# Tail of the DLRM tower kernel: split last gather group, split last Gram transpose, new PSUM home for the last pair chunks, reordered final layers

A Trainium2 kernel in raw Bass, reviewed for correctness before it was run.

## The reference

~~~python
import numpy as np
import jax
import jax.numpy as jnp
def _softmax(x, axis=-1):
    return jax.nn.softmax(x, axis=axis)
def _gelu(x):
    return jax.nn.gelu(x, approximate=True)
def _silu(x):
    return jax.nn.silu(x)
def _sigmoid(x):
    return jax.nn.sigmoid(x)
def _layernorm(x, axis=-1, eps=1e-05):
    m = jnp.mean(x, axis=axis, keepdims=True)
    v = jnp.var(x, axis=axis, keepdims=True)
    return (x - m) / jnp.sqrt(v + eps)
def _scatter_add(tgt, idx, src, axis=0):
    return tgt.at[idx].add(src)
def _segment_sum(src, seg, n):
    return jax.ops.segment_sum(src, seg, n)
kernel_name = 'mk_dlrm_tower_d1_rec_r8_26dd7d'
def setup_inputs(seed: int=0):
    np.random.seed(seed)
    _w = jnp.asarray
    def _rec_inputs():
        import jax
        import jax.numpy as jnp
        _tk = jax.random.key(seed)
        ids = jnp.stack([jax.random.randint(jax.random.fold_in(_tk, 200 + f), (512,), 0, v, jnp.int32) for f, v in enumerate([1250, 1250, 12500, 1000, 1000, 1250, 125000, 1250, 1000, 1250, 1000, 1000, 1250, 12500, 1000, 1250, 12500, 1000, 12500, 1000, 1000, 12500, 12500, 12500, 1000, 1000])], axis=1)
        tbl_0 = 0.05 * jax.random.normal(jax.random.fold_in(_tk, 500 + 0), (1250, 128), jnp.float32)
        tbl_1 = 0.05 * jax.random.normal(jax.random.fold_in(_tk, 500 + 1), (1250, 128), jnp.float32)
        tbl_2 = 0.05 * jax.random.normal(jax.random.fold_in(_tk, 500 + 2), (12500, 128), jnp.float32)
        tbl_3 = 0.05 * jax.random.normal(jax.random.fold_in(_tk, 500 + 3), (1000, 128), jnp.float32)
        tbl_4 = 0.05 * jax.random.normal(jax.random.fold_in(_tk, 500 + 4), (1000, 128), jnp.float32)
        tbl_5 = 0.05 * jax.random.normal(jax.random.fold_in(_tk, 500 + 5), (1250, 128), jnp.float32)
        tbl_6 = 0.05 * jax.random.normal(jax.random.fold_in(_tk, 500 + 6), (125000, 128), jnp.float32)
        tbl_7 = 0.05 * jax.random.normal(jax.random.fold_in(_tk, 500 + 7), (1250, 128), jnp.float32)
        tbl_8 = 0.05 * jax.random.normal(jax.random.fold_in(_tk, 500 + 8), (1000, 128), jnp.float32)
        tbl_9 = 0.05 * jax.random.normal(jax.random.fold_in(_tk, 500 + 9), (1250, 128), jnp.float32)
        tbl_10 = 0.05 * jax.random.normal(jax.random.fold_in(_tk, 500 + 10), (1000, 128), jnp.float32)
        tbl_11 = 0.05 * jax.random.normal(jax.random.fold_in(_tk, 500 + 11), (1000, 128), jnp.float32)
        tbl_12 = 0.05 * jax.random.normal(jax.random.fold_in(_tk, 500 + 12), (1250, 128), jnp.float32)
        tbl_13 = 0.05 * jax.random.normal(jax.random.fold_in(_tk, 500 + 13), (12500, 128), jnp.float32)
        tbl_14 = 0.05 * jax.random.normal(jax.random.fold_in(_tk, 500 + 14), (1000, 128), jnp.float32)
        tbl_15 = 0.05 * jax.random.normal(jax.random.fold_in(_tk, 500 + 15), (1250, 128), jnp.float32)
        tbl_16 = 0.05 * jax.random.normal(jax.random.fold_in(_tk, 500 + 16), (12500, 128), jnp.float32)
        tbl_17 = 0.05 * jax.random.normal(jax.random.fold_in(_tk, 500 + 17), (1000, 128), jnp.float32)
        tbl_18 = 0.05 * jax.random.normal(jax.random.fold_in(_tk, 500 + 18), (12500, 128), jnp.float32)
        tbl_19 = 0.05 * jax.random.normal(jax.random.fold_in(_tk, 500 + 19), (1000, 128), jnp.float32)
        tbl_20 = 0.05 * jax.random.normal(jax.random.fold_in(_tk, 500 + 20), (1000, 128), jnp.float32)
        tbl_21 = 0.05 * jax.random.normal(jax.random.fold_in(_tk, 500 + 21), (12500, 128), jnp.float32)
        tbl_22 = 0.05 * jax.random.normal(jax.random.fold_in(_tk, 500 + 22), (12500, 128), jnp.float32)
        tbl_23 = 0.05 * jax.random.normal(jax.random.fold_in(_tk, 500 + 23), (12500, 128), jnp.float32)
        tbl_24 = 0.05 * jax.random.normal(jax.random.fold_in(_tk, 500 + 24), (1000, 128), jnp.float32)
        tbl_25 = 0.05 * jax.random.normal(jax.random.fold_in(_tk, 500 + 25), (1000, 128), jnp.float32)
        _rk = jax.random.fold_in(_tk, 7)
        r_dense_features = -0.000520686 + 1.00062 * jax.random.normal(jax.random.fold_in(_rk, 101), (512, 128), jnp.float32)
        W_top1 = 0.0405887 * jax.random.normal(jax.random.fold_in(_tk, 801), (607, 512), jnp.float32)
        W_top2 = 0.0441942 * jax.random.normal(jax.random.fold_in(_tk, 802), (512, 256), jnp.float32)
        W_top3 = 0.0625 * jax.random.normal(jax.random.fold_in(_tk, 803), (256, 1), jnp.float32)
        b_top1 = jnp.zeros((512,), jnp.float32)
        b_top2 = jnp.zeros((256,), jnp.float32)
        return (r_dense_features, ids, tbl_0, tbl_1, tbl_2, tbl_3, tbl_4, tbl_5, tbl_6, tbl_7, tbl_8, tbl_9, tbl_10, tbl_11, tbl_12, tbl_13, tbl_14, tbl_15, tbl_16, tbl_17, tbl_18, tbl_19, tbl_20, tbl_21, tbl_22, tbl_23, tbl_24, tbl_25, W_top1, b_top1, W_top2, b_top2, W_top3)
    r_dense_features, ids, tbl_0, tbl_1, tbl_2, tbl_3, tbl_4, tbl_5, tbl_6, tbl_7, tbl_8, tbl_9, tbl_10, tbl_11, tbl_12, tbl_13, tbl_14, tbl_15, tbl_16, tbl_17, tbl_18, tbl_19, tbl_20, tbl_21, tbl_22, tbl_23, tbl_24, tbl_25, W_top1, b_top1, W_top2, b_top2, W_top3 = _rec_inputs()
    def _L0_rec_setup():
        import jax, jax.numpy as jnp
        import numpy as np
        F = 26
        N = F + 1
        _TRIU_I, _TRIU_J = np.triu_indices(N, k=1)
        key = jax.random.key(seed)
        k1, k2 = jax.random.split(key)
        B, D = (2048, 128)
        dense_features = jax.random.normal(k1, (B, D), dtype=jnp.float32)
        sparse_features = jax.random.normal(k2, (B, F, D), dtype=jnp.float32)
        return {'dense_features': dense_features, 'sparse_features': sparse_features}
    _L0_rec_all = _L0_rec_setup()
    _L0_rec_in = {k: v for k, v in _L0_rec_all.items() if k in ()}
    del _L0_rec_all
    return {'r_dense_features': r_dense_features, 'ids': ids, 'tbl_0': tbl_0, 'tbl_1': tbl_1, 'tbl_2': tbl_2, 'tbl_3': tbl_3, 'tbl_4': tbl_4, 'tbl_5': tbl_5, 'tbl_6': tbl_6, 'tbl_7': tbl_7, 'tbl_8': tbl_8, 'tbl_9': tbl_9, 'tbl_10': tbl_10, 'tbl_11': tbl_11, 'tbl_12': tbl_12, 'tbl_13': tbl_13, 'tbl_14': tbl_14, 'tbl_15': tbl_15, 'tbl_16': tbl_16, 'tbl_17': tbl_17, 'tbl_18': tbl_18, 'tbl_19': tbl_19, 'tbl_20': tbl_20, 'tbl_21': tbl_21, 'tbl_22': tbl_22, 'tbl_23': tbl_23, 'tbl_24': tbl_24, 'tbl_25': tbl_25, 'W_top1': W_top1, 'b_top1': b_top1, 'W_top2': W_top2, 'b_top2': b_top2, 'W_top3': W_top3}
def reference(r_dense_features, ids, tbl_0, tbl_1, tbl_2, tbl_3, tbl_4, tbl_5, tbl_6, tbl_7, tbl_8, tbl_9, tbl_10, tbl_11, tbl_12, tbl_13, tbl_14, tbl_15, tbl_16, tbl_17, tbl_18, tbl_19, tbl_20, tbl_21, tbl_22, tbl_23, tbl_24, tbl_25, W_top1, b_top1, W_top2, b_top2, W_top3):
    import jax
    import jax.numpy as jnp
    def _L0_rec_ref(dense_features, sparse_features):
        import jax, jax.numpy as jnp
        import numpy as np
        F = 26
        N = F + 1
        _TRIU_I, _TRIU_J = np.triu_indices(N, k=1)
        combined = jnp.concatenate([dense_features[:, None, :], sparse_features], axis=1)
        interactions = jnp.einsum('bnd,bmd->bnm', combined, combined)
        interactions_flat = interactions[:, _TRIU_I, _TRIU_J]
        return jnp.concatenate([dense_features, interactions_flat], axis=1)
    e = jnp.stack([tbl_0[ids[:, 0]], tbl_1[ids[:, 1]], tbl_2[ids[:, 2]], tbl_3[ids[:, 3]], tbl_4[ids[:, 4]], tbl_5[ids[:, 5]], tbl_6[ids[:, 6]], tbl_7[ids[:, 7]], tbl_8[ids[:, 8]], tbl_9[ids[:, 9]], tbl_10[ids[:, 10]], tbl_11[ids[:, 11]], tbl_12[ids[:, 12]], tbl_13[ids[:, 13]], tbl_14[ids[:, 14]], tbl_15[ids[:, 15]], tbl_16[ids[:, 16]], tbl_17[ids[:, 17]], tbl_18[ids[:, 18]], tbl_19[ids[:, 19]], tbl_20[ids[:, 20]], tbl_21[ids[:, 21]], tbl_22[ids[:, 22]], tbl_23[ids[:, 23]], tbl_24[ids[:, 24]], tbl_25[ids[:, 25]]], axis=1)
    z = _L0_rec_ref(r_dense_features, e)
    z = z.reshape(z.shape[0], -1)
    h = jnp.concatenate([z, r_dense_features], axis=1)
    h = jnp.maximum(h @ W_top1 + b_top1, 0.0)
    h = jnp.maximum(h @ W_top2 + b_top2, 0.0)
    y = h @ W_top3
    return y
_drawn_inputs = setup_inputs
def setup_inputs(seed=0):
    import zlib
    import numpy as np
    out = dict(_drawn_inputs(seed))
    spreads = {'b_top1': (0.0, 0.1), 'b_top2': (0.0, 0.1)}
    factors = {}
    for name, (base, spread) in spreads.items():
        noise = np.random.default_rng([zlib.crc32(name.encode()), seed]).standard_normal(out[name].shape)
        drawn = base * np.exp(spread * noise) if base else spread * noise
        out[name] = jnp.asarray(drawn.astype(out[name].dtype))
    for name, factor in factors.items():
        out[name] = (out[name] * factor).astype(out[name].dtype)
    return out
~~~

## The kernel before

This version passed the check below.

~~~python
from contextlib import ExitStack
import numpy as np
import concourse.bass as bass
from concourse import mybir
ALU = mybir.AluOpType
ACT = mybir.ActivationFunctionType
F32 = mybir.dt.float32
F32R = mybir.dt.float32r
BF16 = mybir.dt.bfloat16
I32 = mybir.dt.int32
I16 = mybir.dt.int16
P = 128
B = 512
D = 128
F = 26
N = F + 1
NPAD = 32
RUN = 2
TILES = B // P
BANK = 512
H1, H2 = 512, 256
M1, M2 = H1 // P, H2 // P
ONEHOT_TABLES = [4, 10, 11, 17, 19, 20, 24, 25, 3, 8, 14]
VP = 125
CHUNKS = [8] * 11
CH = max(CHUNKS)
SIZES = sorted(set(CHUNKS))
FIRST_COLUMN = {c: sum(x + 1 for x in SIZES if x < c) for c in SIZES}
ROW_COLUMNS = sum(c + 1 for c in SIZES)
UNITS = [[0], [1], [2, 3], [4, 5], [6, 7], [8, 9], [10]]
UNIT_OF = [u for u, members in enumerate(UNITS) for _ in members]
COMPARED = [CHUNKS[members[0]] - 1 for members in UNITS]
BEFORE_UNIT = [sum(COMPARED[:u]) for u in range(len(UNITS))]
UNIT_RING = 2
IDROW_RING = 3
SLOTS = max(CHUNKS[members[0]] * len(members) for members in UNITS)
assert sum(UNITS, []) == list(range(len(CHUNKS))) and all(len({CHUNKS[h] for h in m}) == 1 for m in UNITS)
LOW_BEFORE = []
_owed = []
for _u, _members in enumerate(UNITS):
    _end = COMPARED[_u]
    _first_pair = UNITS.index(next(m for m in UNITS if len(m) > 1))
    _places = {_c: [(h, half) for h in _owed] for half, _c in enumerate((0, 1) if _u == _first_pair + 1 else (3, 4))}
    for _c, half in ((4 if _u == _first_pair else _end, 0), (_end, 1)):
        _places[_c] = _places.get(_c, []) + [(_members[0], half)]
    LOW_BEFORE.append(_places)
    _owed = _members[1:]
LOW_AT_END = [(h, half) for h in _owed for half in range(2)]
VP_A = VP // 16 * 16
NOH = len(ONEHOT_TABLES)
TABLE_RING = 4
WORK_RING = 2
ROWS_RING = 2
HALF = B // 2
LOOKUPS = [(h, 0, B) for h in range(NOH - 2)]
LOOKUPS += [(h, a, a + HALF) for a in (0, HALF) for h in (NOH - 2, NOH - 1)]
FIRST_HALF_UP_TO = NOH
GATHERED = [f for f in range(F) if f not in ONEHOT_TABLES]
ORDER = [0] + [f + 1 for f in ONEHOT_TABLES] + [f + 1 for f in GATHERED]
FIRST_GATHERED = 1 + NOH
GROUP_SIZES = [4, 4, 4, 3]
GROUP_STARTS = [sum(GROUP_SIZES[:i]) for i in range(len(GROUP_SIZES))]
GROUPS = [(t, i, k) for t in range(TILES) for i, k in zip(GROUP_STARTS, GROUP_SIZES)]
assert sum(GROUP_SIZES) == len(GATHERED)
AFTER_LOOKUP = [[], [], [], [0], [1], [2], [3], [4], [5], [6], [7]]
LOOKED_UP_BESIDE = sum(len(gs) for gs in AFTER_LOOKUP)
assert sum(AFTER_LOOKUP, []) == list(range(LOOKED_UP_BESIDE)) and len(AFTER_LOOKUP) == FIRST_HALF_UP_TO
GROUPS_UP_TO = [sum(t <= tile for t, _, _ in GROUPS) for tile in range(TILES)]
WARM_UP = 13
GATHERS_PER_LOOKUP = 3
GATHERS_AHEAD = 6
GATHERS_PER_QUARTER = 2
WITH_QUARTERS_FROM = 38
HIGH, LOW = PARTS = range(2)
ROUNDED_IN_HALVES = 2
def rounded(h, half):
    return h + 1 + min(h, ROUNDED_IN_HALVES) + (half if h < ROUNDED_IN_HALVES else 0)
TRI = 3
TRIANGLE = []
_at = 0
for _i in range(0, N, TRI):
    TRIANGLE.append((_i, N - 1 - _i, _at))
    _at += TRI * (N - 1 - _i)
ZC = -(-_at // P)
ZUSED = _at
CHUNK_ENDS = [min(r for r, (_, n, at) in enumerate(TRIANGLE) if at + TRI * n >= min((c + 1) * P, ZUSED)) for c in range(ZC)]
QUARTERS = 4
SPQ = NPAD // QUARTERS
def packed_w1(w1):
    first_row = [D + sum(N - 1 - a for a in range(i)) for i in range(N)]
    packed = np.zeros((ZC * P, H1), w1.dtype)
    for i, length, at in TRIANGLE:
        for u in range(TRI):
            for k, other in enumerate(ORDER[i + u + 1:]):
                low, high = sorted((ORDER[i + u], other))
                packed[at + u * length + k] = w1[first_row[low] + high - low - 1]
    chunks = list(packed.reshape(ZC, P, H1)) + [w1[0:D], w1[w1.shape[0] - D:]]
    return np.ascontiguousarray(np.stack(chunks, axis=1))
def build(nc, dense_by_column, ids, ids_by_table, tables, w1, w2, columns, identity, out):
    with ExitStack() as ctx:
        def sb(name, shape, dt):
            return ctx.enter_context(nc.sbuf_tensor(name, shape, dt))
        def sem(name):
            return ctx.enter_context(nc.semaphore(name))
        ident_sb = sb("ident_sb", [P, P], F32)
        row_id = sb("row_id", [P, ROW_COLUMNS], F32)
        distance = sb("distance", [VP, 2, B], F32)
        first_abs = sb("first_abs", [P, 1], F32)
        ident = ident_sb[:, :]
        zeros = sb("zeros", [P, BANK], BF16)
        ids_sb = sb("ids_sb", [P, TILES, F], I32)
        dense_sb = sb("dense_sb", [D, B], F32)
        rows_sb = sb("rows_sb", [P, ROWS_RING, len(GATHERED), D], F32)
        xt = sb("xt", [P, B // RUN, N, RUN], F32)
        table_sb = sb("table_sb", [P, TABLE_RING, CH * D], F32)
        parts_sb = [sb(f"part{i}_sb", [VP, WORK_RING, CH * D], F32R) for i in PARTS]
        idrow = sb("idrow", [P, IDROW_RING, 2, B], I16)
        onehot = sb("onehot", [VP, UNIT_RING, SLOTS, B], F32R)
        zz = table_sb[:, 0, 0:(N + 1) * NPAD].rearrange("p (m n) -> p m n", n=NPAD)
        z = sb("z", [P, ZC * P], F32)
        zt = table_sb[:, 1, 0:2 * ZC * P].rearrange("p (t c b) -> p t c b", t=2, c=ZC)
        h1 = table_sb[:, 2, 0:2 * H1].rearrange("p (t m b) -> p t m b", t=2, m=M1)
        h2 = table_sb[:, 3, 0:TILES * H2].rearrange("p (t m b) -> p t m b", t=TILES, m=M2)
        w1_sb = sb("w1_sb", [P, ZC + 2, H1], F32)
        w1d = sb("w1d", [P, H1], F32)
        w2_sb = sb("w2_sb", [P, M1, H2], F32)
        columns_sb = sb("columns_sb", [P, M1 + 2 * M2], F32)
        b1_sb = columns_sb[:, 0:M1]
        b2_sb = columns_sb[:, M1:M1 + M2]
        w3_sb = columns_sb[:, M1 + M2:M1 + 2 * M2]
        y_sb = sb("y_sb", [P, P], F32)
        def bank(name, banks=1):
            return ctx.enter_context(nc.psum_tensor(name, [P, banks, BANK], F32))
        ps_a = bank("ps_a", 2)
        ps_rows = bank("ps_rows", 2)
        ps_gram = bank("ps_gram", 2)
        ps_z = bank("ps_z")
        ps_h2 = bank("ps_h2")
        SPB = NPAD // 2
        ids_landed = sem("ids_landed")
        ident_landed = sem("ident_landed")
        row_id_ready = sem("row_id_ready")
        dense_landed = sem("dense_landed")
        w1_landed = sem("w1_landed")
        layers_landed = sem("layers_landed")
        idrow_landed = [sem(f"idrow_landed{i}") for i in range(IDROW_RING)]
        table_landed = [sem(f"table_landed{i}") for i in range(TABLE_RING)]
        group_landed = [sem(f"group_landed{g}") for g in range(len(GROUPS))]
        zeros_ready = sem("zeros_ready")
        gram_zeroed = sem("gram_zeroed")
        w1d_summed = sem("w1d_summed")
        onehot_ready = sem("onehot_ready")
        last_onehot_ready = sem("last_onehot_ready")
        dense_copied = sem("dense_copied")
        distance_ready = sem("distance_ready")
        part_ready = [sem(f"part{i}_ready") for i in PARTS]
        lookup_done = sem("lookup_done")
        lookup_copied = sem("lookup_copied")
        group_turned = sem("group_turned")
        group_copied = sem("group_copied")
        quarter_done = sem("quarter_done")
        blocks_turned = sem("blocks_turned")
        triangle_packed = sem("triangle_packed")
        z_turned = sem("z_turned")
        z_copied = sem("z_copied")
        last_packed = sem("last_packed")
        last_turned = sem("last_turned")
        last_copied = sem("last_copied")
        h1_done = sem("h1_done")
        h1_low_ready = sem("h1_low_ready")
        h1_high_ready = sem("h1_high_ready")
        h2_done = sem("h2_done")
        h2_ready = sem("h2_ready")
        y_done = sem("y_done")
        y_copied = sem("y_copied")
        stored = sem("stored")
        def unit_onehot(u, c):
            members = UNITS[u]
            chunks = CHUNKS[members[0]]
            slots = onehot[:, u % UNIT_RING, 0:len(members) * chunks, :]
            return slots.rearrange("p (i c) b -> p i c b", c=chunks)[:, :, c, :]
        def diagonal(i, length):
            flat, step = zz[:, :, :].rearrange("p m n -> p (m n)"), NPAD + 1
            first = i * step + 1
            return flat[:, first:first + TRI * step].rearrange("p (r l) -> p r l", r=TRI)[:, :, 0:length]
        def h1_block(t, m):
            return ps_a[:, m // 2, (m % 2) * P:(m % 2 + 1) * P]
        def h2_block(t, m):
            if t == TILES - 1:
                return ps_rows[:, m, 0:P]
            return ps_h2[:, 0, m * P:(m + 1) * P]
        def last_z(c):
            return ps_gram[:, c - 1, 0:P] if c else ps_z[:, 0, 0:P]
        def y_row(t):
            return ps_h2[NPAD * t:NPAD * t + 1, 0, H2:H2 + P]
        def load_ids(queue, u):
            first, n = UNITS[u][0], len(UNITS[u])
            queue.dma_start(idrow[:, u % IDROW_RING, 0:n, :], ids_by_table[:, first:first + n, :]) \
                 .then_inc(idrow_landed[u % IDROW_RING], 16)
        def load_first_table(queue, a, b):
            n = CHUNKS[0] * D
            rows = tables[ONEHOT_TABLES[0]].rearrange("(p c) d -> p (c d)", c=CHUNKS[0])
            queue.dma_start(table_sb[a:b, 0, 0:n], rows[a:b, :]).then_inc(table_landed[0], 16)
        block = ctx.enter_context(nc.Block())
        @block.sync
        def _(sp):
            def load_table(h):
                s, f = h % TABLE_RING, ONEHOT_TABLES[h]
                u = UNIT_OF[h]
                if h == UNITS[u][0]:
                    if u >= IDROW_RING:
                        sp.wait_ge(onehot_ready, BEFORE_UNIT[u - IDROW_RING] + COMPARED[u - IDROW_RING])
                        sp.wait_ge(distance_ready, u - IDROW_RING + 1)
                    load_ids(sp, u)
                if h >= TABLE_RING:
                    sp.wait_ge(part_ready[LOW], 2 * (h - TABLE_RING + 1))
                n = CHUNKS[h] * D
                rows = tables[f].rearrange("(p c) d -> p (c d)", c=CHUNKS[h])
                sp.dma_start(table_sb[0:VP_A, s, 0:n], rows[0:VP_A, :]).then_inc(table_landed[s], 16)
                sp.dma_start(table_sb[VP_A:VP, s, 0:n], rows[VP_A:VP, :]).then_inc(table_landed[s], 16)
            sp.dma_start(ids_sb[:, :, :], ids).then_inc(ids_landed, 16)
            load_first_table(sp, 0, VP_A)
            sp.wait_ge(idrow_landed[0], 16)
            for h in range(1, TABLE_RING):
                load_table(h)
            sp.dma_start(dense_sb[:, :], dense_by_column).then_inc(dense_landed, 16)
            sp.dma_start(ident_sb[:, :], identity).then_inc(ident_landed, 16)
            for h in range(TABLE_RING, NOH):
                load_table(h)
            sp.dma_start(w1_sb[:, :, :], w1).then_inc(w1_landed, 16)
            sp.dma_start(w2_sb[:, :, :], w2).then_inc(layers_landed, 16)
            sp.dma_start(columns_sb[:, :], columns).then_inc(layers_landed, 16)
            sp.wait_ge(y_copied, TILES)
            sp.dma_start(out.rearrange("(t p) o -> t (o p)", p=P), y_sb[0:P:NPAD, :]).then_inc(stored, 16)
            sp.wait_ge(stored, 16)
        @block.gpsimd
        def _(pool):
            for c in SIZES:
                first = FIRST_COLUMN[c]
                pool.iota(row_id[:, first:first + c], [[1, c]], base=0, channel_multiplier=c,
                          allow_small_or_imprecise_dtypes=True).then_inc(row_id_ready, 1)
                pool.iota(row_id[:, first + c:first + c + 1], [[1, 1]], base=1 - c, channel_multiplier=-c,
                          allow_small_or_imprecise_dtypes=True).then_inc(row_id_ready, 1)
            pool.wait_ge(ids_landed, 16)
            for g, (t, first, n) in enumerate(GROUPS):
                if t >= ROWS_RING:
                    pool.wait_ge(group_turned, g - ROWS_RING * len(GROUP_SIZES) + 1)
                for k in range(first, first + n):
                    f = GATHERED[k]
                    issued = t * len(GATHERED) + k
                    if issued >= WITH_QUARTERS_FROM:
                        pool.wait_ge(quarter_done, (issued - WITH_QUARTERS_FROM) // GATHERS_PER_QUARTER + 2)
                    elif issued >= GATHERS_AHEAD and (issued - GATHERS_AHEAD) % GATHERS_PER_LOOKUP == 0:
                        lookups = (issued - GATHERS_AHEAD) // GATHERS_PER_LOOKUP + 1
                        pool.wait_ge(lookup_done, min(lookups, len(LOOKUPS)))
                    pool.indirect_dma_start(
                        rows_sb[:, t % ROWS_RING, k, :], None, tables[f],
                        bass.IndirectOffsetOnAxis(ids_sb[:, t, f:f + 1], 0),
                    ).then_inc(group_landed[g], 16)
        @block.tensor
        def _(pe):
            def lookup(i, quarters=range(4)):
                h, a, b = LOOKUPS[i]
                w, chunks, u = h % WORK_RING, CHUNKS[h], UNIT_OF[h]
                member = h - UNITS[u][0]
                if i >= 2 and 0 in quarters:
                    pe.wait_ge(lookup_copied, i - 1)
                for half in range(2):
                    for part in PARTS:
                        if 2 * half + part not in quarters:
                            continue
                        if part == HIGH:
                            pe.wait_ge(part_ready[HIGH], rounded(h, half))
                        else:
                            pe.wait_ge(part_ready[LOW], 2 * h + 1 + half)
                        for c in range(half * chunks // 2, (half + 1) * chunks // 2):
                            if part == HIGH and c < chunks - 1:
                                pe.wait_ge(onehot_ready, BEFORE_UNIT[u] + c + 1)
                            elif part == HIGH:
                                pe.wait_ge(last_onehot_ready, u + 1)
                            last = pe.matmul(ps_a[:, i % 2, a:b], parts_sb[part][:, w, c * D:(c + 1) * D],
                                             unit_onehot(u, c)[:, member, a:b], start=(part == HIGH and c == 0),
                                             stop=(part == LOW and c == chunks - 1))
                if 3 in quarters:
                    last.then_inc(lookup_done, 1)
            def turn_group(g):
                t, first, n = GROUPS[g]
                if g >= 2:
                    pe.wait_ge(group_copied, g - 1)
                if g == 0:
                    pe.wait_ge(ident_landed, 16)
                pe.wait_ge(group_landed[g], 16 * n)
                for slot in range(n):
                    last = pe.transpose(ps_rows[:, g % 2, slot * P:(slot + 1) * P],
                                        rows_sb[:, t % ROWS_RING, first + slot, :], ident)
                last.then_inc(group_turned, 1)
            def gram(t, quarter):
                half, first = divmod(quarter * SPQ, SPB)
                if quarter == 0:
                    pe.wait_ge(group_copied, GROUPS_UP_TO[t])
                    pe.wait_ge(lookup_copied, FIRST_HALF_UP_TO if t < TILES // 2 else len(LOOKUPS))
                    if t == 0:
                        pe.wait_ge(dense_copied, 1)
                        pe.wait_ge(gram_zeroed, 1)
                    else:
                        pe.wait_ge(blocks_turned, t)
                for s in range(first, first + SPQ):
                    for j in range(P // NPAD):
                        b = t * P + j * NPAD + half * SPB + s
                        x = xt[:, b // RUN, :, b % RUN]
                        last = pe.matmul(ps_gram[j * NPAD:j * NPAD + N, half, s * N:(s + 1) * N], x, x,
                                         start=True, stop=True)
                last.then_inc(quarter_done, 1)
            def turn_z(t):
                pe.wait_ge(triangle_packed, t + 1)
                if t:
                    pe.wait_ge(z_copied, t)
                for c in range(ZC):
                    last = pe.transpose(ps_z[:, 0, c * P:(c + 1) * P], z[:, c * P:(c + 1) * P], ident)
                last.then_inc(z_turned, 1)
            def turn_last_z(c):
                pe.wait_ge(last_packed, c + 1)
                if c == 0:
                    pe.wait_ge(z_copied, TILES - 1)
                pe.transpose(last_z(c), z[:, c * P:(c + 1) * P], ident).then_inc(last_turned, 1)
            def layer1_last_pairs(c):
                t = TILES - 1
                pe.wait_ge(last_copied, c + 1)
                for m in range(M1):
                    last = pe.matmul(h1_block(t, m), w1_sb[:, c, m * P:(m + 1) * P],
                                     zt[:, t % 2, c, :], start=False, stop=(c == ZC - 1), skip_group_check=True)
                    if c == ZC - 1 and m % 2:
                        last.then_inc(h1_done, 1)
            def layer1_dense(t, k):
                if k == 0 and t == 0:
                    pe.wait_ge(w1d_summed, 1)
                    pe.wait_ge(lookup_copied, len(LOOKUPS))
                if t:
                    pe.wait_ge(h1_high_ready if k else h1_low_ready, t)
                for m in range(2 * k, 2 * k + 2):
                    pe.matmul(h1_block(t, m), w1d[:, m * P:(m + 1) * P],
                              dense_sb[:, t * P:(t + 1) * P], start=(m % 2 == 0), stop=False, skip_group_check=True)
            def layer1_pairs(t, m):
                if m == 0:
                    if t == 0:
                        pe.wait_ge(w1_landed, 16)
                    pe.wait_ge(z_copied, t + 1)
                for c in range(ZC):
                    last = pe.matmul(h1_block(t, m), w1_sb[:, c, m * P:(m + 1) * P],
                                     zt[:, t % 2, c, :], start=False, stop=(c == ZC - 1), skip_group_check=True)
                if m % 2:
                    last.then_inc(h1_done, 1)
            def layer2(t, half):
                if half == 0:
                    pe.wait_ge(layers_landed, 32)
                    if t:
                        pe.wait_ge(h2_ready, M2 * t)
                pe.wait_ge(h1_high_ready if half else h1_low_ready, t + 1)
                for k in range(half * M1 // 2, (half + 1) * M1 // 2):
                    for m in range(M2):
                        last = pe.matmul(h2_block(t, m), w2_sb[:, k, m * P:(m + 1) * P], h1[:, t % 2, k, :],
                                         start=(k == 0 and m == 0), stop=(k == M1 - 1), skip_group_check=True)
                if half:
                    last.then_inc(h2_done, 1)
            def layer2_last():
                t = TILES - 1
                for half, ready in enumerate((h1_low_ready, h1_high_ready)):
                    pe.wait_ge(ready, t + 1)
                    for m in range(M2):
                        for k in range(half * M1 // 2, (half + 1) * M1 // 2):
                            last = pe.matmul(h2_block(t, m), w2_sb[:, k, m * P:(m + 1) * P], h1[:, t % 2, k, :],
                                             start=(k == 0), stop=(k == M1 - 1))
                        if half:
                            last.then_inc(h2_done, 1)
            def layer3(tiles):
                for k in range(M2):
                    if tiles[-1] == TILES - 1:
                        pe.wait_ge(h2_ready, M2 * (TILES - 1) + k + 1)
                    elif k == 0:
                        pe.wait_ge(h2_ready, M2 * (tiles[-1] + 1))
                    for t in tiles:
                        last = pe.matmul(y_row(t), w3_sb[:, k:k + 1], h2[:, t, k, :],
                                         start=(k == 0), stop=(k == M2 - 1))
                last.then_inc(y_done, 1)
            pe.wait_ge(zeros_ready, 1)
            for _ in range(WARM_UP):
                pe.matmul(ps_z[:, 0, :], zeros[:, 0:P], zeros[:, :], start=True, stop=True)
            for i in range(FIRST_HALF_UP_TO):
                lookup(i)
                for g in AFTER_LOOKUP[i]:
                    turn_group(g)
            lookup(FIRST_HALF_UP_TO, [0, 1])
            gram(0, 0)
            lookup(FIRST_HALF_UP_TO, [2, 3])
            gram(0, 1)
            lookup(FIRST_HALF_UP_TO + 1, [0, 1])
            gram(0, 2)
            gram(0, 3)
            lookup(FIRST_HALF_UP_TO + 1, [2, 3])
            turn_group(8)
            layer1_dense(0, 0)
            layer1_dense(0, 1)
            turn_z(0)
            turn_group(9)
            gram(1, 0)
            layer1_pairs(0, 0)
            layer1_pairs(0, 1)
            gram(1, 1)
            layer1_pairs(0, 2)
            layer1_pairs(0, 3)
            gram(1, 2)
            layer2(0, 0)
            gram(1, 3)
            turn_group(10)
            layer2(0, 1)
            layer1_dense(1, 0)
            turn_group(11)
            layer1_dense(1, 1)
            turn_z(1)
            gram(2, 0)
            layer1_pairs(1, 0)
            layer1_pairs(1, 1)
            gram(2, 1)
            layer1_pairs(1, 2)
            layer1_pairs(1, 3)
            gram(2, 2)
            layer2(1, 0)
            turn_group(12)
            gram(2, 3)
            layer2(1, 1)
            turn_group(13)
            layer1_dense(2, 0)
            layer1_dense(2, 1)
            turn_z(2)
            turn_group(14)
            for m in range(M1):
                layer1_pairs(2, m)
            layer2(2, 0)
            turn_group(15)
            layer1_dense(3, 0)
            gram(3, 0)
            gram(3, 1)
            layer1_dense(3, 1)
            gram(3, 2)
            gram(3, 3)
            layer2(2, 1)
            for c in range(ZC):
                turn_last_z(c)
            for c in range(ZC):
                layer1_last_pairs(c)
            layer3(range(TILES - 1))
            layer2_last()
            layer3([TILES - 1])
        @block.vector
        def _(dve):
            dve.memset(zeros[:, :], 0.0).then_inc(zeros_ready, 1)
            dve.memset(ps_gram[:, :, 0:SPB * N], 0.0).then_inc(gram_zeroed, 1)
            dve.wait_ge(row_id_ready, 2 * len(SIZES))
            def compare(u):
                members, w = UNITS[u], u % IDROW_RING
                n = len(members)
                dve.wait_ge(idrow_landed[w], 16 * (u // IDROW_RING + 1))
                if u >= UNIT_RING:
                    dve.wait_ge(lookup_done, UNITS[u - UNIT_RING][-1] + 1)
                first = FIRST_COLUMN[CHUNKS[members[0]]]
                for c in range(COMPARED[u]):
                    for h, half in LOW_BEFORE[u].get(c, []):
                        make_low(h, half)
                    dve.tensor_scalar(unit_onehot(u, c), idrow[0:VP, w, 0:n, :],
                                      row_id[0:VP, first + c:first + c + 1], None, ALU.is_equal).then_inc(onehot_ready, 1)
                for h, half in LOW_BEFORE[u].get(COMPARED[u], []):
                    make_low(h, half)
            def make_low(h, half):
                s, w, middle = h % TABLE_RING, h % WORK_RING, CHUNKS[h] // 2 * D
                columns = slice(middle, CHUNKS[h] * D) if half else slice(0, middle)
                dve.wait_ge(part_ready[HIGH], rounded(h, half))
                dve.tensor_tensor(parts_sb[LOW][:, w, columns], table_sb[0:VP, s, columns],
                                  parts_sb[HIGH][:, w, columns].bitcast(F32), ALU.subtract).then_inc(part_ready[LOW], 1)
            for u in range(len(UNITS)):
                compare(u)
            for h, half in LOW_AT_END:
                make_low(h, half)
            dve.wait_ge(part_ready[LOW], 2 * NOH)
            dve.memset(z[:, ZUSED:], 0.0)
            dve.wait_ge(w1_landed, 16)
            dve.tensor_tensor(w1d[:, :], w1_sb[:, ZC, :], w1_sb[:, ZC + 1, :], ALU.add).then_inc(w1d_summed, 1)
            def pack(t):
                dve.wait_ge(quarter_done, QUARTERS * (t + 1))
                if t:
                    dve.wait_ge(triangle_packed, t)
                blocks = ps_gram[:, :, 0:SPB * N].rearrange("p k (s m) -> p m k s", m=N)
                dve.transpose(zz[:, 0:N, :], blocks).then_inc(blocks_turned, 1)
                dve.wait_ge(blocks_turned, t + 1)
                if t:
                    dve.wait_ge(z_turned, t)
                for r, (i, length, at) in enumerate(TRIANGLE):
                    last = dve.tensor_copy(
                        z[:, at:at + TRI * length].rearrange("p (r l) -> p r l", r=TRI),
                        diagonal(i, length))
                    if t == TILES - 1 and r in CHUNK_ENDS:
                        last.then_inc(last_packed, 1)
                if t < TILES - 1:
                    last.then_inc(triangle_packed, 1)
            def relu1_high(t):
                dve.wait_ge(h1_done, 2 * (t + 1))
                if t == 0:
                    dve.wait_ge(layers_landed, 32)
                if t >= 2:
                    dve.wait_ge(h2_done, t - 1)
                for m in range(M1 // 2, M1):
                    last = dve.tensor_scalar(h1[:, t % 2, m, :], h1_block(t, m),
                                             b1_sb[:, m:m + 1], 0.0, ALU.add, ALU.max)
                last.then_inc(h1_high_ready, 1)
            pack(0)
            relu1_high(0)
            pack(1)
            relu1_high(1)
            pack(2)
            relu1_high(2)
            pack(3)
            relu1_high(3)
        @block.scalar
        def _(act):
            def round_table(h):
                s, w = h % TABLE_RING, h % WORK_RING
                act.wait_ge(table_landed[s], 32 * (h // TABLE_RING + 1))
                if h >= WORK_RING:
                    act.wait_ge(lookup_done, h - WORK_RING + 1)
                n = CHUNKS[h] * D
                for first, end in ((0, n // 2), (n // 2, n)) if h < ROUNDED_IN_HALVES else ((0, n),):
                    act.copy(parts_sb[HIGH][:, w, first:end], table_sb[0:VP, s, first:end]).then_inc(part_ready[HIGH], 1)
            def last_onehot(u):
                members, w = UNITS[u], u % IDROW_RING
                n, chunks = len(members), CHUNKS[members[0]]
                negated = FIRST_COLUMN[chunks] + chunks
                act.wait_ge(idrow_landed[w], 16 * (u // IDROW_RING + 1))
                if u:
                    act.wait_ge(last_onehot_ready, u)
                act.activation(distance[:, 0:n, :], idrow[0:VP, w, 0:n, :], ACT.Abs, bias=row_id[0:VP, negated:negated + 1]) \
                   .then_inc(distance_ready, 1)
                if u >= UNIT_RING:
                    act.wait_ge(lookup_done, UNITS[u - UNIT_RING][-1] + 1)
                act.wait_ge(distance_ready, u + 1)
                act.activation(unit_onehot(u, chunks - 1), distance[:, 0:n, :], ACT.Relu, bias=1.0, scale=-1.0) \
                   .then_inc(last_onehot_ready, 1)
            def copy_lookup(i):
                h, a, b = LOOKUPS[i]
                act.wait_ge(lookup_done, i + 1)
                act.copy(xt[:, a // RUN:b // RUN, 1 + h, :],
                         ps_a[:, i % 2, a:b].rearrange("p (q r) -> p q r", r=RUN)).then_inc(lookup_copied, 1)
            def copy_group(g):
                t, first, n = GROUPS[g]
                slots = slice(FIRST_GATHERED + first, FIRST_GATHERED + first + n)
                act.wait_ge(group_turned, g + 1)
                act.copy(xt[:, t * P // RUN:(t + 1) * P // RUN, slots, :].rearrange("p q n r -> p n q r"),
                         ps_rows[:, g % 2, 0:n * P].rearrange("p (n q r) -> p n q r", n=n, r=RUN)).then_inc(group_copied, 1)
            def copy_z(t):
                act.wait_ge(z_turned, t + 1)
                if t >= 2:
                    act.wait_ge(h1_done, 2 * (t - 1))
                act.copy(zt[:, t % 2, :, :], ps_z[:, 0, 0:ZC * P].rearrange("p (c b) -> p c b", c=ZC)).then_inc(z_copied, 1)
            def copy_last_z(c):
                act.wait_ge(last_turned, c + 1)
                if c == 0:
                    act.wait_ge(h1_done, 2 * (TILES - 2))
                act.copy(zt[:, (TILES - 1) % 2, c, :], last_z(c)).then_inc(last_copied, 1)
            def relu1_low(t):
                act.wait_ge(h1_done, 2 * t + 1)
                if t == 0:
                    act.wait_ge(layers_landed, 32)
                if t >= 2:
                    act.wait_ge(h2_done, t - 1)
                for m in range(M1 // 2):
                    last = act.activation(h1[:, t % 2, m, :], h1_block(t, m), ACT.Relu, bias=b1_sb[:, m:m + 1])
                last.then_inc(h1_low_ready, 1)
            def relu2(t):
                for m in range(M2):
                    act.wait_ge(h2_done, t + 1 + (m if t == TILES - 1 else 0))
                    act.activation(h2[:, t, m, :], h2_block(t, m), ACT.Relu, bias=b2_sb[:, m:m + 1]) \
                       .then_inc(h2_ready, 1)
            def copy_y(t):
                act.wait_ge(y_done, 2 if t == TILES - 1 else 1)
                act.copy(y_sb[NPAD * t:NPAD * t + 1, :], y_row(t)).then_inc(y_copied, 1)
            load_ids(act, 0)
            load_first_table(act, VP_A, VP)
            act.wait_ge(zeros_ready, 1)
            act.activation(first_abs[:, :], zeros[:, 0:1], ACT.Abs)
            act.wait_ge(row_id_ready, 2 * len(SIZES))
            last_onehot(0)
            for h in range(WORK_RING):
                round_table(h)
            last_onehot(1)
            for h in range(FIRST_HALF_UP_TO):
                copy_lookup(h)
                if h + WORK_RING < NOH:
                    round_table(h + WORK_RING)
                u = UNIT_OF[h]
                if h == UNITS[u][-1] and u + UNIT_RING < len(UNITS):
                    last_onehot(u + UNIT_RING)
                if h == WORK_RING:
                    act.wait_ge(dense_landed, 16)
                    act.copy(xt[:, :, 0, :], dense_sb[:, :].rearrange("p (q r) -> p q r", r=RUN)).then_inc(dense_copied, 1)
                for g in AFTER_LOOKUP[h]:
                    copy_group(g)
            copy_lookup(FIRST_HALF_UP_TO)
            copy_lookup(FIRST_HALF_UP_TO + 1)
            copy_group(8)
            copy_z(0)
            copy_group(9)
            relu1_low(0)
            copy_group(10)
            relu2(0)
            copy_group(11)
            copy_z(1)
            relu1_low(1)
            copy_group(12)
            relu2(1)
            copy_group(13)
            copy_z(2)
            copy_group(14)
            relu1_low(2)
            copy_group(15)
            relu2(2)
            for c in range(ZC):
                copy_last_z(c)
            relu1_low(3)
            for done in range(TILES - 1):
                copy_y(done)
            relu2(TILES - 1)
            copy_y(TILES - 1)
_INPUTS = [f"tbl_{f}" for f in range(F)]
def kernel(**inputs):
    import concourse.bacc as bacc
    from concourse.bass_utils import run_bass_kernel_spmd
    nc = bacc.Bacc("TRN2", target_bir_lowering=False, num_devices=1)
    arrays = {name: np.ascontiguousarray(inputs[name]) for name in _INPUTS}
    arrays["dense_by_column"] = np.ascontiguousarray(np.asarray(inputs["r_dense_features"]).T)
    ids = np.asarray(inputs["ids"])
    by_table = ids.T[ONEHOT_TABLES].astype(np.int16)
    arrays["ids_by_table"] = np.ascontiguousarray(np.broadcast_to(by_table[None, :, :], (P, NOH, B)))
    arrays["ids"] = np.ascontiguousarray(ids.reshape(TILES, P, F).transpose(1, 0, 2))
    arrays["w1"] = packed_w1(np.asarray(inputs["W_top1"]))
    arrays["w2"] = np.ascontiguousarray(np.asarray(inputs["W_top2"]).reshape(M1, P, H2).transpose(1, 0, 2))
    b1, b2, w3 = (np.asarray(inputs[name]) for name in ("b_top1", "b_top2", "W_top3"))
    arrays["columns"] = np.ascontiguousarray(
        np.concatenate([b1.reshape(M1, P).T, b2.reshape(M2, P).T, w3.reshape(M2, P).T], axis=1))
    arrays["identity"] = np.eye(P, dtype=np.float32)
    a = {name: nc.dram_tensor(name, x.shape, mybir.dt.from_np(x.dtype), kind="ExternalInput").ap()
         for name, x in arrays.items()}
    out = nc.dram_tensor("y", (B, 1), F32, kind="ExternalOutput").ap()
    build(nc, a["dense_by_column"], a["ids"], a["ids_by_table"], [a[f"tbl_{f}"] for f in range(F)],
          a["w1"], a["w2"], a["columns"], a["identity"], out)
    result = run_bass_kernel_spmd(nc, [arrays], core_ids=[0])
    return result.results[0]["y"]
~~~

## The change

The change shortens the tail after the last batch tile. The last gather group is cut in two, so only one gathered table is left to turn at the end. The final 32x32-block transpose of the Gram matrix is cut at row 12, so the first two packed chunks can go to the tensor engine while the rest is still being turned; the turned chunks move from `ps_gram` to spare columns of `ps_rows` to leave `ps_gram` free. Layer 2 of tile 2 and layer 3 of tiles 0 to 2 are placed around the last Gram quarters, and the last layer 2 starts on each low block of `h1` as soon as ScalarE has written it.

~~~diff
--- before.py
+++ after.py
@@ -60,8 +60,10 @@
 FIRST_GATHERED = 1 + NOH
 GROUP_SIZES = [4, 4, 4, 3]
 GROUP_STARTS = [sum(GROUP_SIZES[:i]) for i in range(len(GROUP_SIZES))]
 GROUPS = [(t, i, k) for t in range(TILES) for i, k in zip(GROUP_STARTS, GROUP_SIZES)]
+_t, _first, _n = GROUPS.pop()
+GROUPS += [(_t, _first, _n - 1), (_t, _first + _n - 1, 1)]
 assert sum(GROUP_SIZES) == len(GATHERED)
 AFTER_LOOKUP = [[], [], [], [0], [1], [2], [3], [4], [5], [6], [7]]
 LOOKED_UP_BESIDE = sum(len(gs) for gs in AFTER_LOOKUP)
 assert sum(AFTER_LOOKUP, []) == list(range(LOOKED_UP_BESIDE)) and len(AFTER_LOOKUP) == FIRST_HALF_UP_TO
@@ -83,8 +85,9 @@
     _at += TRI * (N - 1 - _i)
 ZC = -(-_at // P)
 ZUSED = _at
 CHUNK_ENDS = [min(r for r, (_, n, at) in enumerate(TRIANGLE) if at + TRI * n >= min((c + 1) * P, ZUSED)) for c in range(ZC)]
+TURNED_FIRST = TRIANGLE[CHUNK_ENDS[1]][0] + TRI
 QUARTERS = 4
 SPQ = NPAD // QUARTERS
 def packed_w1(w1):
     first_row = [D + sum(N - 1 - a for a in range(i)) for i in range(N)]
@@ -189,9 +192,9 @@
             if t == TILES - 1:
                 return ps_rows[:, m, 0:P]
             return ps_h2[:, 0, m * P:(m + 1) * P]
         def last_z(c):
-            return ps_gram[:, c - 1, 0:P] if c else ps_z[:, 0, 0:P]
+            return ps_rows[:, c - 1, P:2 * P] if c else ps_z[:, 0, 0:P]
         def y_row(t):
             return ps_h2[NPAD * t:NPAD * t + 1, 0, H2:H2 + P]
         def load_ids(queue, u):
             first, n = UNITS[u][0], len(UNITS[u])
@@ -243,9 +246,9 @@
                           allow_small_or_imprecise_dtypes=True).then_inc(row_id_ready, 1)
             pool.wait_ge(ids_landed, 16)
             for g, (t, first, n) in enumerate(GROUPS):
                 if t >= ROWS_RING:
-                    pool.wait_ge(group_turned, g - ROWS_RING * len(GROUP_SIZES) + 1)
+                    pool.wait_ge(group_turned, min(g - ROWS_RING * len(GROUP_SIZES) + 1, (t - ROWS_RING + 1) * len(GROUP_SIZES)))
                 for k in range(first, first + n):
                     f = GATHERED[k]
                     issued = t * len(GATHERED) + k
                     if issued >= WITH_QUARTERS_FROM:
@@ -363,16 +366,19 @@
                 if half:
                     last.then_inc(h2_done, 1)
             def layer2_last():
                 t = TILES - 1
-                for half, ready in enumerate((h1_low_ready, h1_high_ready)):
-                    pe.wait_ge(ready, t + 1)
+                for k in range(M1 // 2):
+                    pe.wait_ge(h1_low_ready, t + 1 + k)
                     for m in range(M2):
-                        for k in range(half * M1 // 2, (half + 1) * M1 // 2):
-                            last = pe.matmul(h2_block(t, m), w2_sb[:, k, m * P:(m + 1) * P], h1[:, t % 2, k, :],
-                                             start=(k == 0), stop=(k == M1 - 1))
-                        if half:
-                            last.then_inc(h2_done, 1)
+                        pe.matmul(h2_block(t, m), w2_sb[:, k, m * P:(m + 1) * P], h1[:, t % 2, k, :],
+                                  start=(k == 0), stop=False)
+                pe.wait_ge(h1_high_ready, t + 1)
+                for m in range(M2):
+                    for k in range(M1 // 2, M1):
+                        last = pe.matmul(h2_block(t, m), w2_sb[:, k, m * P:(m + 1) * P], h1[:, t % 2, k, :],
+                                         start=False, stop=(k == M1 - 1))
+                    last.then_inc(h2_done, 1)
             def layer3(tiles):
                 for k in range(M2):
                     if tiles[-1] == TILES - 1:
                         pe.wait_ge(h2_ready, M2 * (TILES - 1) + k + 1)
@@ -434,22 +440,23 @@
             turn_z(2)
             turn_group(14)
             for m in range(M1):
                 layer1_pairs(2, m)
-            layer2(2, 0)
             turn_group(15)
+            turn_group(16)
             layer1_dense(3, 0)
             gram(3, 0)
+            layer2(2, 0)
+            layer2(2, 1)
             gram(3, 1)
             layer1_dense(3, 1)
             gram(3, 2)
             gram(3, 3)
-            layer2(2, 1)
+            layer3(range(TILES - 1))
             for c in range(ZC):
                 turn_last_z(c)
             for c in range(ZC):
                 layer1_last_pairs(c)
-            layer3(range(TILES - 1))
             layer2_last()
             layer3([TILES - 1])
         @block.vector
         def _(dve):
@@ -488,13 +495,17 @@
                 dve.wait_ge(quarter_done, QUARTERS * (t + 1))
                 if t:
                     dve.wait_ge(triangle_packed, t)
                 blocks = ps_gram[:, :, 0:SPB * N].rearrange("p k (s m) -> p m k s", m=N)
-                dve.transpose(zz[:, 0:N, :], blocks).then_inc(blocks_turned, 1)
+                split = TURNED_FIRST if t == TILES - 1 else N
+                dve.transpose(zz[:, 0:split, :], blocks[:, 0:split]).then_inc(blocks_turned, 1)
                 dve.wait_ge(blocks_turned, t + 1)
                 if t:
                     dve.wait_ge(z_turned, t)
                 for r, (i, length, at) in enumerate(TRIANGLE):
+                    if i == split:
+                        dve.transpose(zz[:, split:N, :], blocks[:, split:N]).then_inc(blocks_turned, 1)
+                        dve.wait_ge(blocks_turned, t + 2)
                     last = dve.tensor_copy(
                         z[:, at:at + TRI * length].rearrange("p (r l) -> p r l", r=TRI),
                         diagonal(i, length))
                     if t == TILES - 1 and r in CHUNK_ENDS:
@@ -571,9 +582,10 @@
                 if t >= 2:
                     act.wait_ge(h2_done, t - 1)
                 for m in range(M1 // 2):
                     last = act.activation(h1[:, t % 2, m, :], h1_block(t, m), ACT.Relu, bias=b1_sb[:, m:m + 1])
-                last.then_inc(h1_low_ready, 1)
+                    if t == TILES - 1 or m == M1 // 2 - 1:
+                        last.then_inc(h1_low_ready, 1)
             def relu2(t):
                 for m in range(M2):
                     act.wait_ge(h2_done, t + 1 + (m if t == TILES - 1 else 0))
                     act.activation(h2[:, t, m, :], h2_block(t, m), ACT.Relu, bias=b2_sb[:, m:m + 1]) \
@@ -619,14 +631,15 @@
             copy_z(2)
             copy_group(14)
             relu1_low(2)
             copy_group(15)
+            copy_group(16)
             relu2(2)
+            for done in range(TILES - 1):
+                copy_y(done)
             for c in range(ZC):
                 copy_last_z(c)
             relu1_low(3)
-            for done in range(TILES - 1):
-                copy_y(done)
             relu2(TILES - 1)
             copy_y(TILES - 1)
 _INPUTS = [f"tbl_{f}" for f in range(F)]
 def kernel(**inputs):
~~~

## The check

The check is the build for the chip, then a run in the instruction-level simulator with its race detector on. The run must end, and the outputs must be finite and agree with the reference within bounds. The ways it can end:

A. it passes
B. a data race: two accesses to the same memory (SBUF, PSUM or DRAM) that nothing orders, a PSUM bank conflict among them
C. a semaphore race: a wait that different increments can meet, or an increment or clear that is not ordered with a wait and can change what the wait sees
D. deadlock or hang: instructions wait on each other for ever, whether the build finds the cycle, the simulator stops, or the run times out
E. NaN or inf turns up in an output or on the way
F. wrong values: finite, but they differ from the reference by more than the check allows
G. a read of memory that was never written or still holds another tile's data, or an access out of bounds
H. the build refuses the kernel: no space, an operand or instruction that the hardware rules do not allow, or a check of the builder such as low-precision accumulation
I. the chip stops the program with an error

## The review, before the run

Constants: `TRIANGLE` has nine entries with lengths 26, 23, … 2 and ends 78, 147, 207, 258, 300, 333, 357, 372, 378. So `ZC` = 3, `CHUNK_ENDS` = [1, 3, 8] and `TURNED_FIRST` = 9 + 3 = 12.

**Split transpose (least trusted).** For tile 3 the first transpose fills `zz` rows 0–11.
- `diagonal(9, 17)` starts at 298 and last reads 298 + 66 + 16 = 380, below 12·32 = 384. Entries r = 0..3 therefore need only the first part.
- `if i == split` fires at i = 12, which is a multiple of `TRI`. For other tiles split is 27, which `i` never equals.
- `blocks_turned` goes 3, 4, 5. The waits are `t + 1` = 4 and `t + 2` = 5, and VectorE is its only incrementer. `gram(3, 0)` waits for 3.
- The second transpose writes rows 12–26, disjoint from what the earlier copies read. Reads by `pack(2)` are closed by the `triangle_packed` wait.
- Padding partitions of `ps_gram` still hold the zeros from the memset.

**PSUM under the split.** `turn_last_z(0)` and `turn_last_z(1)` can now run while VectorE still reads both banks of `ps_gram`. The old `last_z(1)` would have collided there. The new one is `ps_rows[:, c - 1, P:2 * P]`, and nothing else in the tail writes `ps_gram`.

**`ps_rows`.**
- Groups 15 and 16 use banks 1 and 0. `turn_group(16)` waits for `group_copied` 15, so the copy of group 14 out of bank 0 is over.
- `gram(3, 0)` waits for `GROUPS_UP_TO[3]` = 17 before any `last_z` write.
- `layer2_last` restarts both banks at columns 0:128. TensorE has by then waited for `last_copied` 3 in `layer1_last_pairs(2)`, so ScalarE's reads of columns 128:256 are finished.
- m = 0 and m = 1 sit in different banks, so each `start=(k == 0)` clears only its own bank. Skill page "PSUM — Partial Sum Buffer" gives the zero region as one bank by the quadrants written.

**Gather ring.** For g = 12..16 the wait is min(g − 7, 8) = 5, 6, 7, 8, 8. Group 16 overwrites slot k = 14, last read by group 7, and 8 covers it. The last gather still needs `quarter_done` 12, which `gram(2, 3)` gives before TensorE needs it. `group_landed` has 17 semaphores, with waits of 32 and 16 on the last two.

**`h1_low_ready`.** Tiles 0–2 give one each and tile 3 gives two, so values run to 5. `layer2_last` waits for 4 then 5. Every other wait is at most 3.

**`h2_done`, `h2_ready`, `y_done`.** `h2_done` reaches 3 from tiles 0–2, then 4 and 5. `relu2(3)` waits for 4 + m. `layer3(range(3))` waits for `h2_ready` 6, so `relu2(2)` has finished reading `ps_h2` before the y rows are written in that bank. `layer3([3])` waits for `h2_ready` 7, which ScalarE gives only after its three early `copy_y` calls.

**Deadlock.**
- ScalarE runs copies 15 and 16, `relu2(2)`, then `copy_y`. The copies feed `gram(3, 0)`, and `layer2(2, ·)` follows it and feeds `relu2(2)`.
- `layer2(2, 1)` needs `relu1_high(2)`, which VectorE runs before `pack(3)`.
- `copy_y` needs `layer3`, which needs only `relu2(2)`. No cycle.

**z and zt.** Chunk 1 reads z up to 256 while r = 4 writes from 258. `zt` slot 1 is guarded by `h1_done` 4, as before.

**Shapes and numerics.** The one-table copy has matching [P, 1, 64, 2] sides. The two transposes cover 12·32 and 15·32 elements, whole blocks. `blocks[:, 0:split]` leaves trailing dimensions unindexed, a small builder risk. The layer 2 sum still runs k = 0..3, so arithmetic is unchanged.

Chances: A 0.91, B 0.03, C 0.01, D 0.01, E 0.005, F 0.015, G 0.005, H 0.01, I 0.005.

Forecast: A.

## The result

The version passed the check. It also gave the right result on a Trainium2 chip.

## Which parts matter

Each of these was run through the same check:

- the change without its part at lines 193 to 247 (from `return ps_gram[:, c - 1, 0:P] if c else ps_z[:, 0, 0:P]`) of the kernel before: failed with a data race ("PsumBankConflict: PSUM bank conflict (core 0): PE WRITE(ps_gram) and the earlier DVE READ(ps_gram) both use PSUM bank 4, partitions 0-31, and nothing orders them: the earlier instruction is DVE instruction #117 and engine PE is only synchronized with DVE instructions through #116. Two engines may not access one 2048-byte PSUM bank within the same 32-partition quadrant at the same time, reads included and whether or not their bytes overlap (here partitions 0-127 on DVE and 0-127 on PE): the bank is one single-ported RAM per partition and the hardware does")
- the change without its part at lines 367 to 442 (from `for half, ready in enumerate((h1_low_ready, h1_high_ready)):`) of the kernel before: deadlocked ("DeadlockException: Deadlock detected! / simulate(): machine quiescent with 11 timeline(s) still parked — deadlock: /   core 0 I-102: parked on SemWait { wait: SyncWait { sync_type: semaphore, id: 157, ant_name: Some("y_copied"), wait_mode: sem_ge_imm, wait_value: Some(4), wait_reg: None }, receive_overhead_ns: 0 }")
- the change without its part at lines 492 to 497 (from `dve.transpose(zz[:, 0:N, :], blocks).then_inc(blocks_turned, 1)`) of the kernel before: passed the check

## Why

**New home for the last chunks.** In the tail, `last_packed` rises after entries r = 1, 3 and 8 of `TRIANGLE`. TensorE may therefore write `last_z(1)` once r = 3 is packed.

In the changed `pack(3)`, VectorE goes on to read both banks of `ps_gram` in `dve.transpose(zz[:, split:N, :], blocks[:, split:N])`, after r = 3. That read is ordered before nothing TensorE waits for at that point. Moving the chunk to `ps_rows[:, c - 1, P:2 * P]` removes the meeting.

The run without lines 193 to 247 decides this: a TensorE write of `ps_gram` met a VectorE read in bank 4. With `ps_a` in banks 0–1 and `ps_rows` in 2–3, bank 4 is `ps_gram[:, 0]`, the old `last_z(1)`. That run also restored the old gather wait. By reading, that wait is only stricter (9 instead of 8 for group 16) and is met early, so it does not explain the conflict.

**The split of the transpose.** The run without lines 492 to 497 passed. One whole transpose is correct with the chunks in `ps_rows`, so the split itself is not needed for correctness.

Its safety with the split rests on two numbers. `TURNED_FIRST` is 12, and entry r = 3 last reads element 380 of `zz`, below 12·32 = 384. Entries from i = 12 come after `dve.wait_ge(blocks_turned, t + 2)`. A smaller `TURNED_FIRST`, say 9, would by reading no longer cover the two chunks with the first transpose: the second one would run before entry r = 3, chunk 1 would wait for it, and the values would stay right (not run).

**`ps_rows` in three uses.** Groups 15 and 16 end before `gram(3, 0)`, which waits for `GROUPS_UP_TO[3]` = 17 copies. The chunk writes come later in TensorE's order. `layer2_last` restarts both banks only after `pe.wait_ge(last_copied, c + 1)` has reached 3, so ScalarE has finished reading columns 128 to 255. By reading, later waits cover these banks a second time: ScalarE raises `h2_ready` to 6 only after copies 15 and 16, and `h1_low_ready` to 4 only after the three chunk copies. Dropping the first wait would therefore expose `xt`, and dropping the second `zt`, rather than `ps_rows` (not run).

**Program order and group 16.** The run without lines 367 to 442 deadlocked. The region holds the inserted `turn_group(16)`, while ScalarE's `copy_group(16)` and the 17-entry `GROUPS` stayed.

In code order, TensorE does `turn_group(15)`, `layer1_dense(3, 0)`, then `gram(3, 0)`. ScalarE does `copy_group(15)`, then `copy_group(16)`. ScalarE then waits for `group_turned` 17, which nothing raises, and TensorE waits in `gram(3, 0)` for `group_copied` 17. VectorE's `pack(3)` and the final `y_copied` wait of 4 starve behind them; the printed message names that last wait.

By line count, the region also takes the new `layer2(2, 1)` call while the old one stays removed, so that cut was incomplete in a second way.

**Counts of the early layer 2.** `h1_low_ready` reaches 3 over tiles 0 to 2 and rises twice in tile 3, to 5. `layer2_last` waits for 4, then 5. All other waits are at most 3. The two `h2_block(3, m)` are in different banks, so opening both with `start=(k == 0)` clears nothing that the other needs, given the one-bank zero region in the Trainium skill's "PSUM — Partial Sum Buffer".

**Early layer 3.** `layer3(range(TILES - 1))` waits for `h2_ready` 6, so `relu2(2)` has left `ps_h2` before the y rows are written there. ScalarE's three `copy_y` calls come before `relu2(3)`, and `layer3([TILES - 1])` needs `h2_ready` 7.

**Not settled.** No run separates the new `layer2_last` loop from the reordering, tests the `min(...)` wait alone, or shows any time gained.

## On a chip

The chip run gave the right result, so the values are settled for the inputs used there. What remains open is how close the orderings come on other timings: the Trainium skill's "PSUM — Partial Sum Buffer" says colliding accesses are not arbitrated and end in an error status and mostly wrong data. No timing figures are shown.

## The review in hindsight

The forecast was right. The deciding step was the paragraph "PSUM under the split", which saw that `turn_last_z(1)` can run while VectorE still reads `ps_gram` and said "The old `last_z(1)` would have collided there". The run with that part left out reports such a conflict, in bank 4.

The `ps_rows` paragraph then closed the new location use by use: 17 group copies before the chunk writes, three chunk copies before the restart of the banks. The deadlock section placed copies 15 and 16 before `gram(3, 0)`. The run in which `turn_group(16)` is missing deadlocked, which agrees with this link by reading, though the same cut also left out `layer2(2, 1)` and the printed message names only `y_copied`.

The review named the split transpose as the place of least trust and bounded its reads with 380 against 384. Its doubt about `blocks[:, 0:split]` was closed by the build. The runs put the sharper risk one paragraph lower: the kernel passes without the split, and with the split it fails unless the chunks move. The review treated that link correctly, so there is no error to correct.

## What to carry to other kernels

When one PSUM read is split so that another engine can start between the halves, look for every write that was safe only because the whole read came first. The check goes by bank and 32-partition quadrant, reads included, so disjoint columns are no protection. When a work item is split into two, check that the stream of every engine that handles it gained the extra step: the turn, the copy and the total waited for must agree, or a wait is never met or is met too early.
